# Conditioned transformer block, gated scan, coupled oscillator integration and block-routed MLP

A Trainium2 kernel in raw Bass, and a series of changes to it. Each change is traced through the code, then its result is given.

The kernel runs one conditioned attention and feed-forward block on 1024 tokens, then a gated recurrent scan, 32 four-stage oscillator steps and a top-4 block-masked MLP. Attention takes four passes of four heads; in each, TensorE fills two alternating PSUM banks, ScalarE empties them with a bias or a plain copy and takes the exponentials, VectorE does the rest of the softmax, and GpSimd spreads the transposed weights into the block-diagonal `ptx`. The semaphores `full` and `free` count fills and empties of each bank, 16 per bank and pass, and `proj_ready` and `proj_added` hand the output projection to the accumulator `acc`. In the oscillator loop VectorE forms the stages, ScalarE the tanh values, TensorE the coupling and GpSimd the term `bp`, ordered by `q_ready`, `p_ready`, `bp_ready` and `coupled`. The class `Own` counts each engine's own steps so that an engine can wait for its own earlier results.

## The inputs

The reference program's inputs, by name, type and shape:

~~~text
x: float32 [32, 32, 256]
cond_2048: float32 [32, 256]
L0_cond_ada_w: float32 [256, 1536]
L0_cond_ada_b: float32 [1536]
L0_cond_qkv_w: float32 [256, 6144]
L0_cond_qkv_b: float32 [6144]
L0_cond_out_w: float32 [2048, 256]
L0_cond_out_b: float32 [256]
L0_cond_ffn_w1: float32 [256, 1024]
L0_cond_ffn_b1: float32 [1024]
L0_cond_ffn_w2: float32 [1024, 256]
L0_cond_ffn_b2: float32 [256]
L0_attn_Wz: float32 [256, 256]
L0_attn_bz: float32 [256]
L0_attn_Wn: float32 [256, 256]
L0_attn_bn: float32 [256]
L0_cond2_coupling: float32 [256, 256]
L0_cond2_bias: float32 [256]
L0_ffn_Wr: float32 [16, 256]
L0_ffn_br: float32 [16]
L0_ffn_W1: float32 [1024, 256]
L0_ffn_W2: float32 [256, 1024]
~~~

## The kernel

This version passes the check below.

~~~python
from contextlib import ExitStack
import concourse.bass as bass
from concourse import mybir
ALU = mybir.AluOpType
ACT = mybir.ActivationFunctionType
F32 = mybir.dt.float32
F16 = mybir.dt.float16
BF16 = mybir.dt.bfloat16
AX_X = mybir.AxisListType.X
P = 128
B, T, D = 32, 32, 256
N = B * T
KB = D // P
H, DH = 16, 128
QUAD = 4
NQUAD = H // QUAD
HALF = N // 2
NH = N // HALF
G = N // P
NB4 = P // T
MLP = 4 * D
MB = MLP // P
NBLK, TOPK = 16, 4
LN_EPS = 1e-6
SCALE = float(DH) ** -0.5
DT, EPSILON, ALPHA, BETA, CLAMP = 0.01, 0.08, 0.7, 0.8, 20.0
STAGE_H = (0.5 * DT, 0.5 * DT, DT, DT / 6.0)
BIG = 3.0e38
VEC = {}
_at = 0
for _name, _n in (("ada_b", 12), ("q_b", H), ("k_b", H), ("v_b", H), ("out_b", KB), ("ffn_b1", MB), ("ffn_b2", KB),
                  ("bz", KB), ("bn", KB), ("c2_b", KB)):
    VEC[_name] = (_at, _at + _n)
    _at += _n
NVEC = _at
SHIFT1, SCALE1, GATE1, SHIFT2, SCALE2, GATE2 = range(6)
USE_PROJ = [0, 12, 18, 24]
USE_V = 4
USE_PV = [16, 22, 28, 30]
USES_PER_PASS = 32
def build(nc, xT, condT, ada_w, vecs, br, wqk, wv, wo, ffn_w1, ffn_w2, wzT, wnT, coupT, wrT, w1T, w2T, out):
    with ExitStack() as ctx:
        def sb(name, shape, dt=F32):
            return ctx.enter_context(nc.sbuf_tensor(name, shape, dt))
        def sem(name):
            return ctx.enter_context(nc.semaphore(name))
        bank = [ctx.enter_context(nc.psum_tensor(f"bank{i}", [P, 512], F32)) for i in range(2)]
        score = ctx.enter_context(nc.psum_tensor("score", [P, 2, 512], F32))
        proj = ctx.enter_context(nc.psum_tensor("proj", [P, KB * NH, 512], F32))
        x_sb = sb("x_sb", [P, KB, N])
        cond_sb = sb("cond_sb", [P, KB, B])
        adaw_sb = sb("adaw_sb", [P, KB, 6 * D])
        vec = sb("vec", [P, NVEC])
        br_sb = sb("br_sb", [P, NBLK])
        wqk_sb = sb("wqk_sb", [P, QUAD, KB, 2, DH])
        wv_sb = sb("wv_sb", [P, KB, QUAD * DH])
        wo_sb = sb("wo_sb", [P, QUAD, D])
        f1_sb = sb("f1_sb", [P, KB, MLP])
        f2_sb = sb("f2_sb", [P, MB, D])
        wz_sb = sb("wz_sb", [P, KB, D])
        wn_sb = sb("wn_sb", [P, KB, D])
        coup_sb = sb("coup_sb", [P, KB, D])
        coup_rest = sb("coup_rest", [P, KB, D])
        coup_parts = [sb(f"coup_part{i}", [P, KB, D], BF16) for i in range(3)]
        wr_sb = sb("wr_sb", [P, KB, NBLK])
        w1_sb = sb("w1_sb", [P, KB, MLP])
        w2_sb = sb("w2_sb", [P, MB, D])
        ones = sb("ones", [P, P])
        ident = sb("ident", [P, P], BF16)
        ada = sb("ada", [P, 6, KB, B])
        centred = sb("centred", [P, KB, HALF])
        square = sb("square", [P, KB, HALF])
        var = sb("var", [P, HALF])
        std = sb("std", [P, HALF])
        rstd = sb("rstd", [P, HALF])
        x1 = sb("x1", [P, KB, N])
        big = sb("big", [P, 2 * 4096])
        qk_sb = big[:, 0:4096].rearrange("p (r w n) -> p r w n", r=2, w=2)
        v_sb = big[:, 4096:8192].rearrange("p (g n) -> p g n", g=G)
        hid = big[:, :].rearrange("p (m n) -> p m n", m=MB)
        ao_sb = sb("ao_sb", [P, QUAD, N])
        smax = sb("smax", [P, G])
        ssum = sb("ssum", [P, G])
        srec = sb("srec", [P, G])
        sc = sb("sc", [P, G, T])
        pe_ = sb("pe_", [P, G, T])
        pn = sb("pn", [P, G, T])
        pt = sb("pt", [P, G, T])
        ptx = sb("ptx", [P, G, P])
        acc = sb("acc", [P, KB, N])
        hb = sb("hb", [P, 2 * KB])
        tz = sb("tz", [P, HALF])
        nn_ = sb("nn_", [P, HALF])
        nneg = square[:, 0]
        tn = sb("tn", [P, HALF])
        npos = sb("npos", [P, HALF])
        za = sb("za", [P, HALF])
        zb = square[:, 1]
        drive = sb("drive", [P, KB, N])
        dbias = sb("dbias", [P, T, KB * B])
        qst = sb("qst", [P, 4, KB * B])
        pst = sb("pst", [P, 4, KB * B])
        trace = wqk_sb[:].rearrange("p j k w d -> p (j k w d)").rearrange("p (k t b) -> p k t b", k=KB, t=T)
        th16 = sb("th16", [P, KB * B], F16)
        th32 = sb("th32", [P, KB * B])
        thlo = sb("thlo", [P, KB * B], F16)
        sq = sb("sq", [P, KB * B])
        cub = sb("cub", [P, KB * B])
        base = sb("base", [P, KB * B])
        qd = sb("qd", [P, 2, KB * B])
        pc = sb("pc", [P, 2, KB * B])
        bp = sb("bp", [P, KB * B])
        rp = sb("rp", [P, KB * B])
        qsum = sb("qsum", [P, KB * B])
        psum_ = sb("psum_", [P, KB * B])
        qn = sb("qn", [P, KB * B])
        lg = sb("lg", [P, G, NBLK + TOPK])
        top8 = sb("top8", [P, G, 8])
        lgr = sb("lgr", [P, G, NBLK + TOPK])
        mask = sb("mask", [P, G, NBLK], BF16)
        maskx = ao_sb[:].rearrange("p j n -> p (j n)").bitcast(BF16).rearrange("p (g n) -> p g n", g=G)
        osb = x1
        def v_(name, j=None):
            a, b = VEC[name]
            return vec[:, a:b] if j is None else vec[:, a + j:a + j + 1]
        x_loaded = sem("x_loaded")
        small_loaded = sem("small_loaded")
        late_loaded = sem("late_loaded")
        qk_loaded = [sem(f"qk_loaded{j}") for j in range(QUAD)]
        v_loaded = sem("v_loaded")
        o_loaded = sem("o_loaded")
        ones_ready = sem("ones_ready")
        ident_ready = sem("ident_ready")
        ada_summed = sem("ada_summed")
        ada_ready = sem("ada_ready")
        mean_ready = sem("mean_ready")
        var_ready = sem("var_ready")
        centred_ready = sem("centred_ready")
        square_ready = sem("square_ready")
        var_copied = sem("var_copied")
        rstd_ready = sem("rstd_ready")
        x1_ready = sem("x1_ready")
        dve_step = sem("dve_step")
        pool_step = sem("pool_step")
        act_step = sem("act_step")
        full = [sem(f"full{i}") for i in range(2)]
        free = [sem(f"free{i}") for i in range(2)]
        scores_ready = sem("scores_ready")
        shifted = sem("shifted")
        exp_ready = sem("exp_ready")
        pt_ready = sem("pt_ready")
        ptx_ready = sem("ptx_ready")
        weights_used = [sem(f"weights_used{j}") for j in range(QUAD)]
        v_weights_used = sem("v_weights_used")
        proj_ready = sem("proj_ready")
        proj_added = sem("proj_added")
        coup_ready = sem("coup_ready")
        hid_ready = sem("hid_ready")
        x3_ready = sem("x3_ready")
        gate_in = sem("gate_in")
        gate_th = sem("gate_th")
        z_ready = sem("z_ready")
        z_used = sem("z_used")
        tn_ready = sem("tn_ready")
        drive_ready = sem("drive_ready")
        q_ready = sem("q_ready")
        th16_ready = sem("th16_ready")
        th32_ready = sem("th32_ready")
        lo_ready = sem("lo_ready")
        coupled = sem("coupled")
        p_ready = sem("p_ready")
        bp_ready = sem("bp_ready")
        logits_ready = sem("logits_ready")
        mask_ready = sem("mask_ready")
        maskb_ready = sem("maskb_ready")
        maskb_used = sem("maskb_used")
        gelu_ready = sem("gelu_ready")
        h_ready = sem("h_ready")
        out_ready = sem("out_ready")
        stored = sem("stored")
        AFTER = NQUAD * USES_PER_PASS
        USE_F1 = [AFTER, AFTER + MB + KB]
        USE_GRU = [AFTER + 2 * (MB + KB) + 2 * KB * h for h in range(NH)]
        USE_G1 = [AFTER + 2 * (MB + KB) + 2 * KB * NH + (MB + KB) * h for h in range(NH)]
        def bank_of(use):
            return use % 2
        def count_of(use, start=0):
            return start * (USES_PER_PASS // 2) + use // 2 + 1
        NPAR = USES_PER_PASS // 2
        class Own:
            def __init__(self, eng, semaphore):
                self.eng, self.sem, self.n, self.base = eng, semaphore, 0, 0
            def step(self, ins):
                ins.then_inc(self.sem, 1)
                self.n += 1
            def wait(self):
                self.eng.wait_ge(self.sem, self.base + self.n)
        block = ctx.enter_context(nc.Block())
        @block.sync
        def _(sp):
            sp.dma_start(x_sb[:, :, 0:HALF], xT[:, :, 0:HALF]).then_inc(x_loaded, 16)
            sp.dma_start(x_sb[:, :, HALF:N], xT[:, :, HALF:N]).then_inc(x_loaded, 16)
            for j in range(QUAD):
                sp.dma_start(wqk_sb[:, j], wqk[j]).then_inc(qk_loaded[j], 16)
            sp.dma_start(wv_sb[:], wv[0]).then_inc(v_loaded, 16)
            sp.dma_start(wo_sb[:], wo[:, 0:QUAD]).then_inc(o_loaded, 16)
            with sp.Fori(0, NQUAD - 1) as i:
                for j in range(QUAD):
                    sp.wait_ge(weights_used[j], i + 1)
                    sp.dma_start(wqk_sb[:, j], wqk[bass.ds(i * QUAD + QUAD + j, 1)].rearrange("a p k w d -> (a p) k w d")
                                 ).then_inc(qk_loaded[j], 16)
                    if j == 0:
                        sp.wait_ge(v_weights_used, i + 1)
                        sp.dma_start(wv_sb[:], wv[bass.ds(i + 1, 1)].rearrange("a p k n -> (a p) k n")
                                     ).then_inc(v_loaded, 16)
                sp.wait_ge(proj_ready, i + 1)
                sp.dma_start(wo_sb[:], wo[:, bass.ds(i * QUAD + QUAD, QUAD)]).then_inc(o_loaded, 16)
            for h in range(NH):
                for ob in range(KB):
                    sp.wait_ge(out_ready, h * KB + ob + 1)
                    sp.dma_start(out[:, ob, h * HALF:(h + 1) * HALF], osb[:, ob, h * HALF:(h + 1) * HALF]
                                 ).then_inc(stored, 16)
            sp.wait_ge(stored, 16 * KB * NH)
        @block.gpsimd
        def _(pool):
            own = Own(pool, pool_step)
            nc.gpsimd.memset(ones[:], 1.0 / D).then_inc(ones_ready, 1)
            own.step(nc.gpsimd.memset(ident[:], 0.0))
            own.wait()
            nc.gpsimd.affine_select(out=ident[:], in_=ident[:], compare_op=ALU.not_equal, fill=1.0, base=0,
                                    pattern=[[-1, P]], channel_multiplier=1).then_inc(ident_ready, 1)
            own.step(nc.gpsimd.memset(ptx[:], 0.0))
            own.wait()
            with pool.Fori(0, NQUAD) as i:
                for j in range(QUAD):
                    pool.wait_ge(pt_ready, i * QUAD + j + 1)
                    for q in range(NB4):
                        s = slice(q * T, (q + 1) * T)
                        nc.gpsimd.tensor_copy(ptx[s, :, s], pt[s]).then_inc(ptx_ready, 1)
            with pool.Fori(0, T) as t:
                for s in range(3):
                    hs = STAGE_H[s]
                    pool.wait_ge(p_ready, t * 4 + s + 1)
                    own.base = 2 + t * 3
                    nc.gpsimd.tensor_scalar(bp[:], pst[:, s], -BETA * hs * EPSILON, hs * EPSILON * ALPHA,
                                            ALU.mult, ALU.add).then_inc(pool_step, 1)
                    pool.wait_ge(pool_step, t * 3 + s + 1 + own.n)
                    nc.gpsimd.tensor_tensor(bp[:], bp[:], pst[:, 0], ALU.add).then_inc(bp_ready, 1)
        @block.scalar
        def _(act):
            own = Own(act, act_step)
            act.dma_start(cond_sb[:], condT).then_inc(small_loaded, 16)
            act.dma_start(adaw_sb[:], ada_w).then_inc(small_loaded, 16)
            act.dma_start(vec[:], vecs).then_inc(small_loaded, 16)
            for dst, src in ((br_sb, br), (f1_sb, ffn_w1), (f2_sb, ffn_w2), (wz_sb, wzT), (wn_sb, wnT),
                             (coup_sb, coupT), (wr_sb, wrT), (w1_sb, w1T), (w2_sb, w2T)):
                act.dma_start(dst[:], src).then_inc(late_loaded, 16)
            def squares(n):
                act.wait_ge(centred_ready, n + 1)
                nc.scalar.activation(square[:], centred[:], ACT.Square).then_inc(square_ready, 1)
            def roots(n):
                act.wait_ge(var_copied, n + 1)
                nc.scalar.activation(std[:], var[:], ACT.Sqrt).then_inc(rstd_ready, 1)
            squares(0)
            roots(0)
            squares(1)
            roots(1)
            with act.Fori(0, NQUAD) as i:
                def empty(use, dst, bias=None):
                    act.wait_ge(full[bank_of(use)], i * NPAR + count_of(use))
                    src = bank[bank_of(use)][:]
                    if bias is None:
                        ins = nc.scalar.activation(dst, src, ACT.Copy)
                    else:
                        ins = nc.scalar.activation(dst, src, ACT.Identity, bias=bias)
                    ins.then_inc(free[bank_of(use)], 1)
                def head_bias(name, j):
                    return vec[:, bass.ds(i * QUAD + (VEC[name][0] + j), 1)]
                def empty_proj(j, k):
                    w, h = k // NH, k % NH
                    empty(USE_PROJ[j] + k, qk_sb[:, j % 2, w, h * HALF:(h + 1) * HALF],
                          head_bias(("q_b", "k_b")[w], j))
                def empty_pv(j):
                    for h in range(NH):
                        empty(USE_PV[j] + h, ao_sb[:, j, h * HALF:(h + 1) * HALF], head_bias("v_b", j))
                def exps(j):
                    act.wait_ge(shifted, i * (QUAD * NB4) + NB4 * (j + 1))
                    nc.scalar.activation(pe_[:], sc[:], ACT.Exp, scale=SCALE).then_inc(exp_ready, 1)
                for k in range(4):
                    empty_proj(0, k)
                for g in range(G):
                    empty(USE_V + g, v_sb[:, g])
                    if g == 2:
                        exps(0)
                for j in range(QUAD):
                    if j + 1 < QUAD:
                        for k in range(4):
                            empty_proj(j + 1, k)
                            if k == 1 and j >= 1:
                                exps(j)
                    else:
                        exps(j)
                    empty_pv(j)
            def empty(use, dst, func, bias=0.0, scale=1.0):
                act.wait_ge(full[bank_of(use)], count_of(use))
                nc.scalar.activation(dst, bank[bank_of(use)][:], func, bias=bias, scale=scale
                                     ).then_inc(free[bank_of(use)], 1)
            for h in range(NH):
                squares(NH + h)
                roots(NH + h)
            for h in range(NH):
                for m in range(MB):
                    if h == 0 and m == 0:
                        act.wait_ge(proj_ready, NQUAD)
                    empty(USE_F1[h] + m, hid[:, m, h * HALF:(h + 1) * HALF], ACT.Gelu, bias=v_("ffn_b1", m))
            act.wait_ge(coup_ready, 1)
            n = 0
            for h in range(NH):
                for ob in range(KB):
                    use = USE_GRU[h] + 2 * ob
                    if n:
                        act.wait_ge(z_used, n)
                    empty(use, tz[:], ACT.Tanh, bias=hb[:, ob:ob + 1], scale=0.5)
                    empty(use + 1, nn_[:], ACT.Identity, bias=v_("bn", ob))
                    act.wait_ge(gate_in, n + 1)
                    nc.scalar.activation(tn[:], nneg, ACT.Tanh, scale=0.5).then_inc(tn_ready, 1)
                    n += 1
            with act.Fori(0, T) as t:
                for s in range(4):
                    act.wait_ge(q_ready, t * 4 + s + 1)
                    nc.scalar.activation(th16[:], qst[:, s], ACT.Tanh).then_inc(th16_ready, 1)
                    nc.scalar.activation(th32[:], qst[:, s], ACT.Tanh).then_inc(th32_ready, 1)
            for h in range(NH):
                for m in range(MB):
                    empty(USE_G1[h] + m, hid[:, m, h * HALF:(h + 1) * HALF], ACT.Gelu)
        @block.tensor
        def _(pe):
            def mm(dst, lhsT, rhs, start, stop, **kw):
                return nc.tensor.matmul(dst, lhsT, rhs, start=start, stop=stop, **kw)
            pe.wait_ge(small_loaded, 48)
            pe.wait_ge(ones_ready, 1)
            for c in range(6 * KB):
                for k in range(KB):
                    last = mm(score[:, 0, c * B:(c + 1) * B], adaw_sb[:, k, c * P:(c + 1) * P], cond_sb[:, k],
                              k == 0, k == KB - 1)
            last.then_inc(ada_summed, 1)
            def mean_of(src, n):
                h = n % NH
                for k in range(KB):
                    last = mm(proj[:, h], ones[:], src[:, k, h * HALF:(h + 1) * HALF], k == 0, k == KB - 1)
                last.then_inc(mean_ready, 1)
            def var_of(n):
                pe.wait_ge(square_ready, n + 1)
                for k in range(KB):
                    last = mm(proj[:, NH + n % NH], ones[:], square[:, k], k == 0, k == KB - 1)
                last.then_inc(var_ready, 1)
            pe.wait_ge(x_loaded, 32)
            for h in range(NH):
                mean_of(x_sb, h)
            for h in range(NH):
                var_of(h)
            pe.wait_ge(x1_ready, NH)
            with pe.Fori(0, NQUAD) as i:
                def fill(use):
                    pe.wait_ge(free[bank_of(use)], i * NPAR + count_of(use))
                    return bank[bank_of(use)]
                def taken(use):
                    pe.wait_ge(free[bank_of(use)], i * NPAR + count_of(use) + 1)
                def project(j):
                    pe.wait_ge(qk_loaded[j], i * 16 + 16)
                    for w in range(2):
                        for h in range(NH):
                            use = USE_PROJ[j] + w * NH + h
                            dst = fill(use)
                            for k in range(KB):
                                last = mm(dst[:], wqk_sb[:, j, k, w], x1[:, k, h * HALF:(h + 1) * HALF],
                                          k == 0, k == KB - 1)
                                if j == 1 and w == 0 and h == 0 and k == 0:
                                    last.then_inc(v_weights_used, 1)
                            last.then_inc(full[bank_of(use)], 1)
                def scores(j):
                    taken(USE_PROJ[j] + 2)
                    taken(USE_PROJ[j] + 3)
                    for g in range(G):
                        last = mm(score[:, g // 4, (g % 4) * P:(g % 4 + 1) * P], qk_sb[:, j % 2, 0, g * P:(g + 1) * P],
                                  qk_sb[:, j % 2, 1, g * P:(g + 1) * P], True, True)
                        if g == 0:
                            last.then_inc(weights_used[j], 1)
                    last.then_inc(scores_ready, 1)
                def values():
                    pe.wait_ge(v_loaded, i * 16 + 16)
                    for g in range(G):
                        use = USE_V + g
                        dst = fill(use)
                        for k in range(KB):
                            last = mm(dst[:], x1[:, k, g * P:(g + 1) * P], wv_sb[:, k], k == 0, k == KB - 1)
                        last.then_inc(full[bank_of(use)], 1)
                def mix(j):
                    if j == 0:
                        taken(USE_V + G - 2)
                        taken(USE_V + G - 1)
                    pe.wait_ge(ptx_ready, i * (QUAD * NB4) + NB4 * (j + 1))
                    for h in range(NH):
                        use = USE_PV[j] + h
                        dst = fill(use)
                        for g in range(4 * h, 4 * h + 4):
                            last = mm(dst[:, (g % 4) * P:(g % 4 + 1) * P], v_sb[:, g, j * DH:(j + 1) * DH],
                                      ptx[:, g], True, True)
                        last.then_inc(full[bank_of(use)], 1)
                def out_project(j):
                    taken(USE_PV[j])
                    taken(USE_PV[j] + 1)
                    if j == 0:
                        pe.wait_ge(o_loaded, i * 16 + 16)
                        pe.wait_ge(proj_added, i * (KB * NH) + KB * NH)
                    for ob in range(KB):
                        for h in range(NH):
                            last = mm(proj[:, ob * NH + h], wo_sb[:, j, ob * P:(ob + 1) * P],
                                      ao_sb[:, j, h * HALF:(h + 1) * HALF], j == 0, j == QUAD - 1,
                                      skip_group_check=True)
                    if j == QUAD - 1:
                        last.then_inc(proj_ready, 1)
                project(0)
                scores(0)
                values()
                for j in range(QUAD):
                    if j + 1 < QUAD:
                        project(j + 1)
                    mix(j)
                    if j + 1 < QUAD:
                        scores(j + 1)
                    if j == 1:
                        out_project(0)
                    if j == 2:
                        out_project(1)
                        out_project(2)
                out_project(QUAD - 1)
            def fill(use):
                pe.wait_ge(free[bank_of(use)], count_of(use))
                return bank[bank_of(use)]
            def product(use, weights, rhs, nk):
                dst = fill(use)
                for k in range(nk):
                    last = mm(dst[:], weights(k), rhs(k), k == 0, k == nk - 1)
                last.then_inc(full[bank_of(use)], 1)
            pe.wait_ge(proj_added, KB * NH * (NQUAD + 1) + 1)
            for h in range(NH):
                mean_of(acc, NH + h)
            for h in range(NH):
                var_of(NH + h)
            pe.wait_ge(late_loaded, 9 * 16)
            for h in range(NH):
                s = slice(h * HALF, (h + 1) * HALF)
                pe.wait_ge(x1_ready, NH + h + 1)
                for m in range(MB):
                    product(USE_F1[h] + m, lambda k: f1_sb[:, k, m * P:(m + 1) * P], lambda k: x1[:, k, s], KB)
                for b in range(2):
                    pe.wait_ge(free[b], count_of(USE_F1[h] + MB - 2 + b) + 1)
                for ob in range(KB):
                    product(USE_F1[h] + MB + ob, lambda k: f2_sb[:, k, ob * P:(ob + 1) * P], lambda k: hid[:, k, s], MB)
            for h in range(NH):
                s = slice(h * HALF, (h + 1) * HALF)
                pe.wait_ge(x3_ready, (h + 1) * KB)
                for ob in range(KB):
                    for w, weights in enumerate((wz_sb, wn_sb)):
                        product(USE_GRU[h] + 2 * ob + w, lambda k: weights[:, k, ob * P:(ob + 1) * P],
                                lambda k: acc[:, k, s], KB)
            with pe.Fori(0, T) as t:
                for s in range(4):
                    dst = score[:, 0]
                    pe.wait_ge(th16_ready, t * 4 + s + 1)
                    first = True
                    for parts, src, ready in ((coup_parts, th16, None), (coup_parts[0:2], thlo, lo_ready)):
                        if ready is not None:
                            pe.wait_ge(ready, t * 4 + s + 1)
                        for part in parts:
                            for ob in range(KB):
                                for k in range(KB):
                                    last = mm(dst[:, ob * B:(ob + 1) * B], part[:, k, ob * P:(ob + 1) * P],
                                              src[:, k * B:(k + 1) * B], first, False, skip_group_check=True)
                                    first = False
                    last.then_inc(coupled, 1)
            flat = trace.rearrange("p k t b -> p k (t b)")
            pe.wait_ge(q_ready, 4 * T + 1)
            for g in range(G):
                for k in range(KB):
                    last = mm(score[:, 1, g * NBLK:(g + 1) * NBLK], flat[:, k, g * P:(g + 1) * P], wr_sb[:, k],
                              k == 0, k == KB - 1)
            last.then_inc(logits_ready, 1)
            n = 0
            for h in range(NH):
                s = slice(h * HALF, (h + 1) * HALF)
                for m in range(MB):
                    product(USE_G1[h] + m, lambda k: w1_sb[:, k, m * P:(m + 1) * P], lambda k: flat[:, k, s], KB)
                    if h == 0 and m == 0:
                        pe.wait_ge(mask_ready, G)
                    if n >= 4:
                        pe.wait_ge(maskb_used, n - 3)
                    for g in range(4):
                        last = mm(proj[:, n % 4, g * P:(g + 1) * P], maskx[:, 4 * h + g, m * P:(m + 1) * P],
                                  ident[:], True, True)
                    last.then_inc(maskb_ready, 1)
                    n += 1
                pe.wait_ge(h_ready, (h + 1) * MB)
                for ob in range(KB):
                    product(USE_G1[h] + MB + ob, lambda k: w2_sb[:, k, ob * P:(ob + 1) * P], lambda k: hid[:, k, s], MB)
        @block.vector
        def _(dve):
            own = Own(dve, dve_step)
            V = nc.vector
            for b in range(2):
                V.memset(sq[:, b:b + 1], 0.0).then_inc(free[b], 1)
            for k in range(KB * NH):
                V.memset(smax[:, k:k + 1], 0.0).then_inc(proj_added, 1)
            own.step(V.memset(acc[:], 0.0))
            own.step(V.memset(lg[:, :, NBLK:], BIG))
            dve.wait_ge(small_loaded, 48)
            dve.wait_ge(ada_summed, 1)
            own.step(V.tensor_tensor(
                ada[:].rearrange("p a k b -> p (a k) b"), score[:, 0, 0:12 * B].rearrange("p (a b) -> p a b", b=B),
                v_("ada_b").unsqueeze(2).broadcast_to([P, 12, B]), ALU.add))
            own.wait()
            for c in (SCALE1, SCALE2):
                own.step(V.tensor_scalar(ada[:, c], ada[:, c], 1.0, None, ALU.add))
            def mod(c, k, h):
                nb = HALF // T
                return ada[:, c, k, h * nb:(h + 1) * nb].unsqueeze(2).broadcast_to([P, nb, T])
            def tok(ap):
                return ap.rearrange("p (b t) -> p b t", t=T)
            def norm(src, n, shift, scale):
                h = n % NH
                s = slice(h * HALF, (h + 1) * HALF)
                dve.wait_ge(mean_ready, n + 1)
                if n:
                    dve.wait_ge(square_ready, n)
                for k in range(KB):
                    last = V.tensor_tensor(centred[:, k], src[:, k, s], proj[:, h], ALU.subtract)
                    if k < KB - 1:
                        own.step(last)
                last.then_inc(centred_ready, 1)
                dve.wait_ge(var_ready, n + 1)
                V.tensor_scalar(var[:], proj[:, NH + h], LN_EPS, None, ALU.add).then_inc(var_copied, 1)
                dve.wait_ge(rstd_ready, n + 1)
                own.step(V.reciprocal(rstd[:], std[:]))
                own.wait()
                own.step(V.tensor_tensor(std[:], rstd[:], rstd[:], ALU.mult))
                own.wait()
                own.step(V.scalar_tensor_tensor(std[:], std[:], -0.5, var[:], ALU.mult, ALU.mult))
                own.wait()
                own.step(V.scalar_tensor_tensor(rstd[:], std[:], 1.5, rstd[:], ALU.add, ALU.mult))
                own.wait()
                for k in range(KB):
                    own.step(V.tensor_tensor(x1[:, k, s], centred[:, k], rstd[:], ALU.mult))
                own.wait()
                for k in range(KB):
                    own.step(V.tensor_tensor(tok(x1[:, k, s]), tok(x1[:, k, s]), mod(scale, k, h), ALU.mult))
                own.wait()
                for k in range(KB):
                    last = V.tensor_tensor(tok(x1[:, k, s]), tok(x1[:, k, s]), mod(shift, k, h), ALU.add)
                    if k < KB - 1:
                        own.step(last)
                last.then_inc(x1_ready, 1)
            dve.wait_ge(x_loaded, 32)
            for h in range(NH):
                norm(x_sb, h, SHIFT1, SCALE1)
            own.wait()
            STEPS = QUAD * (NB4 + 3)
            start = own.n
            s8 = score[:].rearrange("p a (g s) -> p (a g) s", g=4)
            with dve.Fori(0, NQUAD) as i:
                own.n, own.base = 0, i * STEPS + start
                for j in range(QUAD):
                    dve.wait_ge(scores_ready, i * QUAD + j + 1)
                    for q in range(NB4):
                        s = slice(q * T, (q + 1) * T)
                        own.step(V.tensor_reduce(smax[s], s8[s, :, s], AX_X, ALU.max))
                    own.wait()
                    for q in range(NB4):
                        s = slice(q * T, (q + 1) * T)
                        V.tensor_tensor(sc[s], s8[s, :, s], smax[s].unsqueeze(2).broadcast_to([T, G, T]), ALU.subtract
                                        ).then_inc(shifted, 1)
                    dve.wait_ge(exp_ready, i * QUAD + j + 1)
                    own.step(V.tensor_reduce(ssum[:], pe_[:], AX_X, ALU.add))
                    own.wait()
                    own.step(V.reciprocal(srec[:], ssum[:]))
                    own.wait()
                    own.step(V.tensor_tensor(pn[:], pe_[:], srec[:].unsqueeze(2).broadcast_to([P, G, T]), ALU.mult))
                    own.wait()
                    V.transpose(pt[:].rearrange("p g t -> p (g t)"), pn[:].rearrange("p g t -> p (g t)")
                                ).then_inc(pt_ready, 1)
                assert own.n == STEPS
                dve.wait_ge(proj_ready, i + 1)
                for ob in range(KB):
                    for h in range(NH):
                        a = acc[:, ob, h * HALF:(h + 1) * HALF]
                        V.tensor_tensor(a, a, proj[:, ob * NH + h], ALU.add).then_inc(proj_added, 1)
            own.n, own.base = start + NQUAD * STEPS, 0
            dve.wait_ge(proj_added, KB * NH * (NQUAD + 1))
            def gated(dst, src, bias, gate, ob, h, also):
                own.step(V.tensor_scalar(dst, src, bias, None, ALU.add))
                own.wait()
                own.step(V.tensor_tensor(tok(dst), tok(dst), mod(gate, ob, h), ALU.mult))
                own.wait()
                return V.tensor_tensor(dst, dst, also, ALU.add)
            for ob in range(KB):
                for h in range(NH):
                    s = slice(h * HALF, (h + 1) * HALF)
                    last = gated(acc[:, ob, s], acc[:, ob, s], v_("out_b", ob), GATE1, ob, h, x_sb[:, ob, s])
                    if (ob, h) != (KB - 1, NH - 1):
                        own.step(last)
            last.then_inc(proj_added, 1)
            dve.wait_ge(proj_added, KB * NH * (NQUAD + 1) + 1)
            own.wait()
            for h in range(NH):
                norm(acc, NH + h, SHIFT2, SCALE2)
            dve.wait_ge(late_loaded, 9 * 16)
            own.step(V.tensor_copy(coup_parts[0][:], coup_sb[:]))
            own.wait()
            own.step(V.tensor_tensor(coup_rest[:], coup_sb[:], coup_parts[0][:], ALU.subtract))
            own.wait()
            own.step(V.tensor_copy(coup_parts[1][:], coup_rest[:]))
            own.wait()
            own.step(V.tensor_tensor(coup_parts[2][:], coup_rest[:], coup_parts[1][:], ALU.subtract))
            own.step(V.tensor_scalar(hb[:, 0:KB], v_("bz"), 0.5, None, ALU.mult))
            own.wait()
            V.memset(hb[:, KB:2 * KB], 0.0).then_inc(coup_ready, 1)
            def wait_full(use):
                dve.wait_ge(full[bank_of(use)], count_of(use))
            for h in range(NH):
                s = slice(h * HALF, (h + 1) * HALF)
                for ob in range(KB):
                    use = USE_F1[h] + MB + ob
                    wait_full(use)
                    tmp = centred[:, ob]
                    own.step(V.tensor_scalar(tmp, bank[bank_of(use)][:], v_("ffn_b2", ob), None, ALU.add))
                    own.wait()
                    V.tensor_tensor(tok(tmp), tok(tmp), mod(GATE2, ob, h), ALU.mult).then_inc(free[bank_of(use)], 1)
                    dve.wait_ge(free[bank_of(use)], count_of(use) + 1)
                    V.tensor_tensor(acc[:, ob, s], acc[:, ob, s], tmp, ALU.add).then_inc(x3_ready, 1)
            n = 0
            for h in range(NH):
                s = slice(h * HALF, (h + 1) * HALF)
                for ob in range(KB):
                    use = USE_GRU[h] + 2 * ob
                    dve.wait_ge(free[bank_of(use)], count_of(use) + 1)
                    own.step(V.tensor_scalar(za[:], tz[:], -0.5, 0.5, ALU.mult, ALU.add))
                    own.step(V.tensor_scalar(zb, tz[:], 0.5, 0.5, ALU.mult, ALU.add))
                    dve.wait_ge(free[bank_of(use + 1)], count_of(use + 1) + 1)
                    V.tensor_scalar(nneg, nn_[:], 0.0, None, ALU.min).then_inc(gate_in, 1)
                    own.step(V.tensor_scalar(npos[:], nn_[:], 0.0, 0.5, ALU.max, ALU.add))
                    dve.wait_ge(tn_ready, n + 1)
                    own.wait()
                    own.step(V.scalar_tensor_tensor(npos[:], tn[:], 0.5, npos[:], ALU.mult, ALU.add))
                    own.wait()
                    own.step(V.tensor_tensor(zb, zb, npos[:], ALU.mult))
                    own.wait()
                    a0, b0 = tok(za[:])[:, :, 0:1], tok(zb)[:, :, 0:1]
                    own.step(V.scalar_tensor_tensor(b0, a0, 0.5, b0, ALU.mult, ALU.add))
                    own.wait()
                    own.step(V.memset(a0, 0.0))
                    own.wait()
                    own.step(V.tensor_tensor_scan(npos[:], za[:], zb, 0.0, ALU.mult, ALU.add))
                    own.wait()
                    V.tensor_tensor(drive[:, ob, s], x_sb[:, ob, s], npos[:], ALU.add).then_inc(z_used, 1)
                    dve.wait_ge(z_used, n + 1)
                    n += 1
            for ob in range(KB):
                own.step(V.tensor_scalar(dbias[:, :, ob * B:(ob + 1) * B],
                                         drive[:, ob].rearrange("p (b t) -> p t b", t=T), v_("c2_b", ob), None, ALU.add))
            own.step(V.tensor_copy(pst[:, 0], cond_sb[:].rearrange("p k b -> p (k b)")))
            own.wait()
            V.tensor_copy(qst[:, 0], cond_sb[:].rearrange("p k b -> p (k b)")).then_inc(q_ready, 1)
            dve.wait_ge(q_ready, 1)
            H1, H2, H6 = STAGE_H[0], STAGE_H[2], STAGE_H[3]
            RK = 31
            start = own.n
            with dve.Fori(0, T) as t:
                own.n, own.base = 0, t * RK + start
                d_t = dbias[:, bass.ds(t, 1)].rearrange("p a c -> p (a c)")
                V.memset(psum_[:, 0:1], 0.0).then_inc(p_ready, 1)
                own.step(V.scalar_tensor_tensor(qd[:, 0], d_t, H1, qst[:, 0], ALU.mult, ALU.add))
                own.step(V.scalar_tensor_tensor(qd[:, 1], d_t, H2, qst[:, 0], ALU.mult, ALU.add))
                own.wait()
                own.step(V.scalar_tensor_tensor(rp[:], pst[:, 0], -H1, qd[:, 0], ALU.mult, ALU.add))
                for s in range(4):
                    hs = STAGE_H[s]
                    own.step(V.tensor_tensor(sq[:], qst[:, s], qst[:, s], ALU.mult))
                    if s == 3:
                        own.step(V.scalar_tensor_tensor(qsum[:], qst[:, 3], 1.0 / 3.0, qsum[:], ALU.mult, ALU.add))
                    own.wait()
                    own.step(V.scalar_tensor_tensor(cub[:], sq[:], -3.0, qst[:, s], ALU.add, ALU.mult))
                    if s == 3:
                        own.step(V.scalar_tensor_tensor(rp[:], pst[:, 3], -H6, qsum[:], ALU.mult, ALU.add))
                    dve.wait_ge(th32_ready, t * 4 + s + 1)
                    V.tensor_tensor(thlo[:], th32[:], th16[:], ALU.subtract).then_inc(lo_ready, 1)
                    own.wait()
                    own.step(V.scalar_tensor_tensor(base[:], cub[:], -hs / 3.0, rp[:], ALU.mult, ALU.add))
                    own.wait()
                    if s < 3:
                        dve.wait_ge(bp_ready, t * 3 + s + 1)
                        V.scalar_tensor_tensor(pst[:, s + 1], qst[:, s], hs * EPSILON, bp[:], ALU.mult, ALU.add
                                               ).then_inc(p_ready, 1)
                        dve.wait_ge(p_ready, t * 4 + s + 2)
                        if s < 2:
                            own.step(V.scalar_tensor_tensor(rp[:], pst[:, s + 1], -STAGE_H[s + 1], qd[:, s], ALU.mult,
                                                            ALU.add))
                        dve.wait_ge(coupled, t * 4 + s + 1)
                        V.scalar_tensor_tensor(qst[:, s + 1], score[:, 0, 0:KB * B], hs, base[:], ALU.mult, ALU.add
                                               ).then_inc(q_ready, 1)
                        dve.wait_ge(q_ready, t * 4 + s + 2)
                        if s == 0:
                            own.step(V.tensor_tensor(qsum[:], qst[:, 1], qst[:, 0], ALU.subtract))
                            own.step(V.tensor_tensor(psum_[:], pst[:, 1], pst[:, 0], ALU.subtract))
                        if s == 1:
                            own.step(V.scalar_tensor_tensor(qsum[:], qst[:, 2], 2.0, qsum[:], ALU.mult, ALU.add))
                            own.step(V.scalar_tensor_tensor(psum_[:], pst[:, 2], 2.0, psum_[:], ALU.mult, ALU.add))
                            own.wait()
                            own.step(V.tensor_scalar(qsum[:], qsum[:], 1.0 / 3.0, None, ALU.mult))
                            own.step(V.tensor_scalar(psum_[:], psum_[:], 1.0 / 3.0, H6 * EPSILON * ALPHA, ALU.mult,
                                                     ALU.add))
                            own.wait()
                            own.step(V.scalar_tensor_tensor(qsum[:], d_t, H6, qsum[:], ALU.mult, ALU.add))
                        if s == 2:
                            own.step(V.scalar_tensor_tensor(psum_[:], pst[:, 3], 1.0 / 3.0 - H6 * EPSILON * BETA,
                                                            psum_[:], ALU.mult, ALU.add))
                    else:
                        own.step(V.scalar_tensor_tensor(psum_[:], qst[:, 3], H6 * EPSILON, psum_[:], ALU.mult, ALU.add))
                        own.wait()
                        own.step(V.tensor_scalar(pst[:, 0], psum_[:], CLAMP, -CLAMP, ALU.min, ALU.max))
                        dve.wait_ge(coupled, t * 4 + 4)
                        own.step(V.scalar_tensor_tensor(qn[:], score[:, 0, 0:KB * B], H6, base[:], ALU.mult, ALU.add))
                        own.wait()
                        own.step(V.tensor_scalar(trace[:, :, bass.ds(t, 1), :].rearrange("p k a b -> p (k a) b"),
                                                 qn[:].rearrange("p (k b) -> p k b", k=KB), CLAMP, -CLAMP,
                                                 ALU.min, ALU.max))
                        V.tensor_scalar(qst[:, 0], qn[:], CLAMP, -CLAMP, ALU.min, ALU.max).then_inc(q_ready, 1)
                        dve.wait_ge(q_ready, t * 4 + 5)
                        own.wait()
                assert own.n == RK, own.n
            own.n, own.base = start + T * RK, 0
            dve.wait_ge(logits_ready, 1)
            own.step(V.tensor_tensor(lg[:, :, 0:NBLK], score[:, 1, 0:G * NBLK].rearrange("p (g c) -> p g c", g=G),
                                     br_sb[:].unsqueeze(1).broadcast_to([P, G, NBLK]), ALU.add))
            own.wait()
            for g in range(G):
                own.step(V.max(top8[:, g], lg[:, g]))
            own.wait()
            for g in range(G):
                own.step(V.match_replace(lgr[:, g], top8[:, g], lg[:, g], -BIG))
            own.wait()
            own.step(V.tensor_scalar(mask[:], lgr[:, :, 0:NBLK], -BIG, None, ALU.is_equal))
            own.wait()
            for g in range(G):
                V.tensor_copy(maskx[:, g].rearrange("p (c r) -> p c r", c=NBLK),
                              mask[:, g].unsqueeze(2).broadcast_to([P, NBLK, MLP // NBLK])).then_inc(mask_ready, 1)
            n = 0
            for h in range(NH):
                s = slice(h * HALF, (h + 1) * HALF)
                for m in range(MB):
                    use = USE_G1[h] + m
                    dve.wait_ge(free[bank_of(use)], count_of(use) + 1)
                    dve.wait_ge(maskb_ready, n + 1)
                    V.tensor_tensor(hid[:, m, s], hid[:, m, s], proj[:, n % 4], ALU.mult).then_inc(h_ready, 1)
                    n += 1
                    dve.wait_ge(h_ready, n)
                    V.memset(smax[:, 0:1], 0.0).then_inc(maskb_used, 1)
                for ob in range(KB):
                    use = USE_G1[h] + MB + ob
                    wait_full(use)
                    V.tensor_tensor(osb[:, ob, s].rearrange("p (t b) -> p t b", b=B),
                                    bank[bank_of(use)][:].rearrange("p (t b) -> p t b", b=B),
                                    drive[:, ob].rearrange("p (b t) -> p t b", t=T)[:, h * T // 2:(h + 1) * T // 2],
                                    ALU.add).then_inc(out_ready, 1)
                    if h == 0:
                        dve.wait_ge(out_ready, ob + 1)
                        V.memset(smax[:, 1:2], 0.0).then_inc(free[bank_of(use)], 1)
def kernel(**inputs):
    import numpy as np
    import concourse.bacc as bacc
    from concourse.bass_utils import run_bass_kernel_spmd
    a = {k: np.asarray(v) for k, v in inputs.items()}
    def rows(w, *shape):
        return w.reshape(-1, P, *w.shape[1:]).swapaxes(0, 1).reshape(P, -1, *(shape or w.shape[1:]))
    def column(v):
        return v.reshape(-1, P).T
    qkv = a["L0_cond_qkv_w"].reshape(KB, P, 3, H, DH)
    arrays = {
        "xT": rows(a["x"].transpose(2, 0, 1).reshape(D, N)),
        "condT": rows(a["cond_2048"].T),
        "ada_w": rows(a["L0_cond_ada_w"]),
        "vecs": np.concatenate([column(v) for v in (
            a["L0_cond_ada_b"], *a["L0_cond_qkv_b"].reshape(3, -1), a["L0_cond_out_b"], a["L0_cond_ffn_b1"],
            a["L0_cond_ffn_b2"], a["L0_attn_bz"], a["L0_attn_bn"], a["L0_cond2_bias"])], axis=1),
        "br": np.repeat(a["L0_ffn_br"][None], P, axis=0),
        "wqk": qkv[:, :, 0:2].transpose(3, 1, 0, 2, 4),
        "wv": qkv[:, :, 2].reshape(KB, P, NQUAD, QUAD * DH).transpose(2, 1, 0, 3),
        "wo": a["L0_cond_out_w"].reshape(H, DH, D).transpose(1, 0, 2),
        "ffn_w1": rows(a["L0_cond_ffn_w1"]),
        "ffn_w2": rows(a["L0_cond_ffn_w2"]),
        "wzT": rows(a["L0_attn_Wz"].T),
        "wnT": rows(a["L0_attn_Wn"].T),
        "coupT": rows(a["L0_cond2_coupling"].T),
        "wrT": rows(a["L0_ffn_Wr"].T),
        "w1T": rows(a["L0_ffn_W1"].T),
        "w2T": rows(a["L0_ffn_W2"].T),
    }
    arrays = {k: np.ascontiguousarray(v) for k, v in arrays.items()}
    nc = bacc.Bacc("TRN2", target_bir_lowering=False, num_devices=1)
    args = [nc.dram_tensor(k, v.shape, mybir.dt.from_np(v.dtype), kind="ExternalInput").ap() for k, v in arrays.items()]
    out = nc.dram_tensor("out_0_dram", (P, KB, N), F32, kind="ExternalOutput").ap()
    build(nc, *args, out)
    r = run_bass_kernel_spmd(nc, [arrays], core_ids=[0])
    got = r.results[0]["out_0_dram"].reshape(P, KB, T, B)
    return np.ascontiguousarray(got.transpose(3, 2, 1, 0).reshape(B, T, D))
~~~

## The check

Each version is built for the chip and then run in the instruction-level simulator with its race detector on. The run must end, and the outputs must be finite and agree with the reference within bounds. A version can fail by a data race (a PSUM bank conflict among them), a semaphore race, a deadlock, NaN or inf, wrong values, a read of memory that it has not written, or a refusal by the build. The simulator fills memory that was never written with NaN and refuses most reads of bytes that still belong to an earlier tile.

## Change 1, to the kernel above

~~~diff
--- before.py
+++ after.py
@@ -79,6 +79,7 @@
         v_sb = big[:, 4096:8192].rearrange("p (g n) -> p g n", g=G)
         hid = big[:, :].rearrange("p (m n) -> p m n", m=MB)
         ao_sb = sb("ao_sb", [P, QUAD, N])
+        pass_b = sb("pass_b", [P, 3, QUAD])
         smax = sb("smax", [P, G])
         ssum = sb("ssum", [P, G])
         srec = sb("srec", [P, G])
@@ -108,7 +109,8 @@
         cub = sb("cub", [P, KB * B])
         base = sb("base", [P, KB * B])
         qd = sb("qd", [P, 2, KB * B])
-        pc = sb("pc", [P, 2, KB * B])
+        pc = sb("pc", [P, KB * B])
+        pfac = sb("pfac", [P, 3, KB * B])
         bp = sb("bp", [P, KB * B])
         rp = sb("rp", [P, KB * B])
         qsum = sb("qsum", [P, KB * B])
@@ -236,16 +238,21 @@
                     pool.wait_ge(pt_ready, i * QUAD + j + 1)
                     for q in range(NB4):
                         s = slice(q * T, (q + 1) * T)
-                        nc.gpsimd.tensor_copy(ptx[s, :, s], pt[s]).then_inc(ptx_ready, 1)
+                        nc.gpsimd.tensor_tensor(ptx[s, :, s], pt[s], pt[s], ALU.max).then_inc(ptx_ready, 1)
+            for s in range(3):
+                own.step(nc.gpsimd.memset(pfac[:, s], -BETA * STAGE_H[s] * EPSILON))
+            own.wait()
+            start = own.n
             with pool.Fori(0, T) as t:
+                own.n, own.base = 0, t * 5 + start
                 for s in range(3):
-                    hs = STAGE_H[s]
                     pool.wait_ge(p_ready, t * 4 + s + 1)
-                    own.base = 2 + t * 3
-                    nc.gpsimd.tensor_scalar(bp[:], pst[:, s], -BETA * hs * EPSILON, hs * EPSILON * ALPHA,
-                                            ALU.mult, ALU.add).then_inc(pool_step, 1)
-                    pool.wait_ge(pool_step, t * 3 + s + 1 + own.n)
-                    nc.gpsimd.tensor_tensor(bp[:], bp[:], pst[:, 0], ALU.add).then_inc(bp_ready, 1)
+                    own.step(nc.gpsimd.tensor_tensor(bp[:], pst[:, s], pfac[:, s], ALU.mult))
+                    if s != 1:
+                        own.step(nc.gpsimd.tensor_scalar(pc[:], pst[:, 0], STAGE_H[s] * EPSILON * ALPHA, None, ALU.add))
+                    own.wait()
+                    nc.gpsimd.tensor_tensor(bp[:], bp[:], pc[:], ALU.add).then_inc(bp_ready, 1)
+                assert own.n == 5
         @block.scalar
         def _(act):
             own = Own(act, act_step)
@@ -275,7 +282,11 @@
                         ins = nc.scalar.activation(dst, src, ACT.Identity, bias=bias)
                     ins.then_inc(free[bank_of(use)], 1)
                 def head_bias(name, j):
-                    return vec[:, bass.ds(i * QUAD + (VEC[name][0] + j), 1)]
+                    return pass_b[:, ("q_b", "k_b", "v_b").index(name), j:j + 1]
+                for w, name in enumerate(("q_b", "k_b", "v_b")):
+                    nc.scalar.activation(pass_b[:, w], vec[:, bass.ds(i * QUAD + VEC[name][0], QUAD)], ACT.Copy
+                                         ).then_inc(act_step, 1)
+                act.wait_ge(act_step, i * 3 + 3)
                 def empty_proj(j, k):
                     w, h = k // NH, k % NH
                     empty(USE_PROJ[j] + k, qk_sb[:, j % 2, w, h * HALF:(h + 1) * HALF],
~~~

The change stages head biases in `pass_b` on the scalar engine, fills `ptx` with a self-maximum of `pt`, and rebuilds `bp` from `pfac` and `pc`. Two things are to be checked: whether `pc` holds the right sum, unread by an earlier add, whenever it is written or reused across stages, and whether the `pass_b` copies read a loaded `vec` and land before `head_bias` is used.

`pc` is written under `if s != 1:`, so at stages 0 and 2, as `pst[:, 0]` plus `STAGE_H[s] * EPSILON * ALPHA`. Stage 1 reuses it, and the first two entries of `STAGE_H` are both `0.5 * DT`. The stage 2 write follows `p_ready` 4t+3, which VectorE raises after waiting for `bp_ready` 3t+2, the add of stage 1. The sum is right and already read.

The copies follow `roots(1)`, whose `var_copied` comes after `dve.wait_ge(small_loaded, 48)`, so `vec` is loaded. `act.wait_ge(act_step, i * 3 + 3)` covers all three copies before `head_bias` is used.

`ptx` is filled by `nc.gpsimd.tensor_tensor(ptx[s, :, s], pt[s], pt[s], ALU.max)`, with `F32` inputs and output. For a floating-point output the Pool engine's two-tensor operation has only pow, add, subtract and mult. Maximum is not among them, so the build refuses the line. The next pass's copies also overwrite `pass_b` unordered against its last reads, but that race needs a running program, and the refusal comes first.

Verdict: the build refuses it.

Result: the version was refused by the build.

~~~text
AssertionError: tensor_tensor on nc.gpsimd: max with in0 dt.float32, in1 dt.float32 and out dt.float32 has no Pool-engine datapath: with a floating-point out the Pool engine runs only pow, or add, subtract and mult on floating-point inputs (neuron-cc: NCC_IBIR766 "the Pool engine only supports pow/add/subtract/mult for float TensorTensor", or NCC_IXCG966 / NCC_IXCG083 when in0 is a 32- or 64-bit integer); use nc.vector.tensor_tensor
  line 822, in kernel: build(nc, *args, out)
  line 226, in build: @block.gpsimd
  line 241, in _: nc.gpsimd.tensor_tensor(ptx[s, :, s], pt[s], pt[s], ALU.max).then_inc(ptx_ready, 1)
~~~

## Change 2, to the kernel above

~~~diff
--- before.py
+++ after.py
@@ -79,6 +79,7 @@
         v_sb = big[:, 4096:8192].rearrange("p (g n) -> p g n", g=G)
         hid = big[:, :].rearrange("p (m n) -> p m n", m=MB)
         ao_sb = sb("ao_sb", [P, QUAD, N])
+        pass_b = sb("pass_b", [P, 3, QUAD])
         smax = sb("smax", [P, G])
         ssum = sb("ssum", [P, G])
         srec = sb("srec", [P, G])
@@ -86,6 +87,7 @@
         pe_ = sb("pe_", [P, G, T])
         pn = sb("pn", [P, G, T])
         pt = sb("pt", [P, G, T])
+        unit = sb("unit", [P, G, T])
         ptx = sb("ptx", [P, G, P])
         acc = sb("acc", [P, KB, N])
         hb = sb("hb", [P, 2 * KB])
@@ -108,7 +110,8 @@
         cub = sb("cub", [P, KB * B])
         base = sb("base", [P, KB * B])
         qd = sb("qd", [P, 2, KB * B])
-        pc = sb("pc", [P, 2, KB * B])
+        pc = sb("pc", [P, KB * B])
+        pfac = sb("pfac", [P, 3, KB * B])
         bp = sb("bp", [P, KB * B])
         rp = sb("rp", [P, KB * B])
         qsum = sb("qsum", [P, KB * B])
@@ -230,22 +233,28 @@
             nc.gpsimd.affine_select(out=ident[:], in_=ident[:], compare_op=ALU.not_equal, fill=1.0, base=0,
                                     pattern=[[-1, P]], channel_multiplier=1).then_inc(ident_ready, 1)
             own.step(nc.gpsimd.memset(ptx[:], 0.0))
+            own.step(nc.gpsimd.memset(unit[:], 1.0))
             own.wait()
             with pool.Fori(0, NQUAD) as i:
                 for j in range(QUAD):
                     pool.wait_ge(pt_ready, i * QUAD + j + 1)
                     for q in range(NB4):
                         s = slice(q * T, (q + 1) * T)
-                        nc.gpsimd.tensor_copy(ptx[s, :, s], pt[s]).then_inc(ptx_ready, 1)
+                        nc.gpsimd.tensor_tensor(ptx[s, :, s], pt[s], unit[s], ALU.mult).then_inc(ptx_ready, 1)
+            for s in range(3):
+                own.step(nc.gpsimd.memset(pfac[:, s], -BETA * STAGE_H[s] * EPSILON))
+            own.wait()
+            start = own.n
             with pool.Fori(0, T) as t:
+                own.n, own.base = 0, t * 5 + start
                 for s in range(3):
-                    hs = STAGE_H[s]
                     pool.wait_ge(p_ready, t * 4 + s + 1)
-                    own.base = 2 + t * 3
-                    nc.gpsimd.tensor_scalar(bp[:], pst[:, s], -BETA * hs * EPSILON, hs * EPSILON * ALPHA,
-                                            ALU.mult, ALU.add).then_inc(pool_step, 1)
-                    pool.wait_ge(pool_step, t * 3 + s + 1 + own.n)
-                    nc.gpsimd.tensor_tensor(bp[:], bp[:], pst[:, 0], ALU.add).then_inc(bp_ready, 1)
+                    own.step(nc.gpsimd.tensor_tensor(bp[:], pst[:, s], pfac[:, s], ALU.mult))
+                    if s != 1:
+                        own.step(nc.gpsimd.tensor_scalar(pc[:], pst[:, 0], STAGE_H[s] * EPSILON * ALPHA, None, ALU.add))
+                    own.wait()
+                    nc.gpsimd.tensor_tensor(bp[:], bp[:], pc[:], ALU.add).then_inc(bp_ready, 1)
+                assert own.n == 5
         @block.scalar
         def _(act):
             own = Own(act, act_step)
@@ -275,7 +284,11 @@
                         ins = nc.scalar.activation(dst, src, ACT.Identity, bias=bias)
                     ins.then_inc(free[bank_of(use)], 1)
                 def head_bias(name, j):
-                    return vec[:, bass.ds(i * QUAD + (VEC[name][0] + j), 1)]
+                    return pass_b[:, ("q_b", "k_b", "v_b").index(name), j:j + 1]
+                for w, name in enumerate(("q_b", "k_b", "v_b")):
+                    nc.scalar.activation(pass_b[:, w], vec[:, bass.ds(i * QUAD + VEC[name][0], QUAD)], ACT.Copy
+                                         ).then_inc(act_step, 1)
+                act.wait_ge(act_step, i * 3 + 3)
                 def empty_proj(j, k):
                     w, h = k // NH, k % NH
                     empty(USE_PROJ[j] + k, qk_sb[:, j % 2, w, h * HALF:(h + 1) * HALF],
~~~

The change stages head biases in `pass_b` on the scalar engine, fills `ptx` by multiplying `pt` with `unit`, and rebuilds `bp` from `pfac` and `pc`. Two things are to be checked: whether the `pool_step` totals that `own.wait` demands match the increments issued in every step, and whether each `pass_b` copy follows the load of `vec` and every earlier read of `pass_b`.

Memsets of `ident`, `ptx` and `unit` make three steps on `pool_step`, and the three of `pfac` make six, so `start` is 6. Each trip of the `T` loop issues two steps at stage 0, one at stage 1 and two at stage 2. The waits ask for 5t+6 plus 2, 3 and 5, so totals and increments agree.

The copies follow `roots(1)`, and through `var_copied` also `dve.wait_ge(small_loaded, 48)`, so `vec` is loaded. The last readers in a pass are the two ACTIVATEs of `empty_pv(3)`, with `pass_b[:, 2, 3:4]` as bias. The next pass opens with the copies, and the third writes `pass_b[:, 2]`; `act.wait_ge(act_step, i * 3 + 3)` stands behind it. The Trainium skill, "ScalarE: Activation LUTs", states that back-to-back ACTIVATEs overlap, so queue order does not finish the read.

The second pass therefore writes `pass_b` in a race with that read. The `pfac` memsets, unordered behind the last `ptx` writes, are a second hazard, but they are issued only after all four passes.

Verdict: it fails with a data race.

Result: the version failed with a data race.

~~~text
RaceCondition: Single-core race (core 0)
WRITE(pass_b) without proper synchronization with prior op READ(pass_b) which is Activation instruction #55, but this WRITE is only synchronized with Activation instructions through #53.
Prior Instruction I-373 : ACT Activation wait:S[full1]>=R[Activation_tmp_366] out=[dt.float32@ao_sb_set+3584:[[4096, 128], [1, 512]]] in=[dt.float32@bank1_set:[[512, 128], [1, 512]], dt.float32@pass_b_set+11:[[12, 128], [1, 1]], 1, 0] func=ActivationFunctionType.Identity  update:S[free1]++1
Current Instruction I-262 : ACT Activation out=[dt.float32@pass_b_set+8:[[12, 128], [1, 4]]] in=[dt.float32@vec_set:R[Activation_tmp_260][[78, 128], [1, 4]], 0, 1, 0] func=ActivationFunctionType.Copy  update:S[act_step]++1
~~~

## Change 3, to the kernel above

~~~diff
--- before.py
+++ after.py
@@ -79,6 +79,7 @@
         v_sb = big[:, 4096:8192].rearrange("p (g n) -> p g n", g=G)
         hid = big[:, :].rearrange("p (m n) -> p m n", m=MB)
         ao_sb = sb("ao_sb", [P, QUAD, N])
+        pass_b = sb("pass_b", [P, 3, QUAD])
         smax = sb("smax", [P, G])
         ssum = sb("ssum", [P, G])
         srec = sb("srec", [P, G])
@@ -86,6 +87,7 @@
         pe_ = sb("pe_", [P, G, T])
         pn = sb("pn", [P, G, T])
         pt = sb("pt", [P, G, T])
+        unit = sb("unit", [P, G, T])
         ptx = sb("ptx", [P, G, P])
         acc = sb("acc", [P, KB, N])
         hb = sb("hb", [P, 2 * KB])
@@ -108,7 +110,8 @@
         cub = sb("cub", [P, KB * B])
         base = sb("base", [P, KB * B])
         qd = sb("qd", [P, 2, KB * B])
-        pc = sb("pc", [P, 2, KB * B])
+        pc = sb("pc", [P, KB * B])
+        pfac = sb("pfac", [P, 3, KB * B])
         bp = sb("bp", [P, KB * B])
         rp = sb("rp", [P, KB * B])
         qsum = sb("qsum", [P, KB * B])
@@ -145,6 +148,7 @@
         act_step = sem("act_step")
         full = [sem(f"full{i}") for i in range(2)]
         free = [sem(f"free{i}") for i in range(2)]
+        bias_ready = sem("bias_ready")
         scores_ready = sem("scores_ready")
         shifted = sem("shifted")
         exp_ready = sem("exp_ready")
@@ -230,22 +234,28 @@
             nc.gpsimd.affine_select(out=ident[:], in_=ident[:], compare_op=ALU.not_equal, fill=1.0, base=0,
                                     pattern=[[-1, P]], channel_multiplier=1).then_inc(ident_ready, 1)
             own.step(nc.gpsimd.memset(ptx[:], 0.0))
+            own.step(nc.gpsimd.memset(unit[:], 1.0))
             own.wait()
             with pool.Fori(0, NQUAD) as i:
                 for j in range(QUAD):
                     pool.wait_ge(pt_ready, i * QUAD + j + 1)
                     for q in range(NB4):
                         s = slice(q * T, (q + 1) * T)
-                        nc.gpsimd.tensor_copy(ptx[s, :, s], pt[s]).then_inc(ptx_ready, 1)
+                        nc.gpsimd.tensor_tensor(ptx[s, :, s], pt[s], unit[s], ALU.mult).then_inc(ptx_ready, 1)
+            for s in range(3):
+                own.step(nc.gpsimd.memset(pfac[:, s], -BETA * STAGE_H[s] * EPSILON))
+            own.wait()
+            start = own.n
             with pool.Fori(0, T) as t:
+                own.n, own.base = 0, t * 5 + start
                 for s in range(3):
-                    hs = STAGE_H[s]
                     pool.wait_ge(p_ready, t * 4 + s + 1)
-                    own.base = 2 + t * 3
-                    nc.gpsimd.tensor_scalar(bp[:], pst[:, s], -BETA * hs * EPSILON, hs * EPSILON * ALPHA,
-                                            ALU.mult, ALU.add).then_inc(pool_step, 1)
-                    pool.wait_ge(pool_step, t * 3 + s + 1 + own.n)
-                    nc.gpsimd.tensor_tensor(bp[:], bp[:], pst[:, 0], ALU.add).then_inc(bp_ready, 1)
+                    own.step(nc.gpsimd.tensor_tensor(bp[:], pst[:, s], pfac[:, s], ALU.mult))
+                    if s != 1:
+                        own.step(nc.gpsimd.tensor_scalar(pc[:], pst[:, 0], STAGE_H[s] * EPSILON * ALPHA, None, ALU.add))
+                    own.wait()
+                    nc.gpsimd.tensor_tensor(bp[:], bp[:], pc[:], ALU.add).then_inc(bp_ready, 1)
+                assert own.n == 5
         @block.scalar
         def _(act):
             own = Own(act, act_step)
@@ -275,7 +285,8 @@
                         ins = nc.scalar.activation(dst, src, ACT.Identity, bias=bias)
                     ins.then_inc(free[bank_of(use)], 1)
                 def head_bias(name, j):
-                    return vec[:, bass.ds(i * QUAD + (VEC[name][0] + j), 1)]
+                    return pass_b[:, ("q_b", "k_b", "v_b").index(name), j:j + 1]
+                act.wait_ge(bias_ready, i * 3 + 3)
                 def empty_proj(j, k):
                     w, h = k // NH, k % NH
                     empty(USE_PROJ[j] + k, qk_sb[:, j % 2, w, h * HALF:(h + 1) * HALF],
@@ -569,6 +580,9 @@
             s8 = score[:].rearrange("p a (g s) -> p (a g) s", g=4)
             with dve.Fori(0, NQUAD) as i:
                 own.n, own.base = 0, i * STEPS + start
+                for w, name in enumerate(("q_b", "k_b", "v_b")):
+                    V.tensor_scalar(pass_b[:, w], vec[:, bass.ds(i * QUAD + VEC[name][0], QUAD)], 1.0, None, ALU.mult
+                                    ).then_inc(bias_ready, 1)
                 for j in range(QUAD):
                     dve.wait_ge(scores_ready, i * QUAD + j + 1)
                     for q in range(NB4):
~~~

The change has the vector engine write head biases into `pass_b` under `bias_ready`, multiplies `pt` by `unit` into `ptx`, and rebuilds `bp` from `pfac` and `pc`. Two things are to be checked: whether the scalar engine has finished reading `pass_b` before the next pass overwrites it, and whether `pc` written at stage 0 is still correct when stage 1 adds it to `bp`.

Every read of `pass_b` is an `empty` with a bias, and each raises `free`. A bank takes 16 empties a pass, on top of 1 from the starting memset. `out_project(QUAD - 1)` waits through `taken(USE_PV[j])` and its neighbour for 16i+17 on both banks, then raises `proj_ready`. VectorE passes `dve.wait_ge(proj_ready, i + 1)` before the next pass, so the reads precede the rewrite.

`pc` at stage 0 is `pst[:, 0]` plus `STAGE_H[0] * EPSILON * ALPHA`. Stage 1 needs the same step, `0.5 * DT`, and `pst[:, 0]` changes only at stage 3, so the value is correct.

The pass loop ends with four `ptx` products of 32 partitions each, and the `pfac` memsets follow directly; `own.wait()` stands behind them and counts only `pool_step`. The Trainium skill, "GPSIMD Engine Reference", states that consecutive Pool instructions are no barrier between Q7 cores. Cores are dealt from an instruction's first partition: the q = 1 product gives partitions 32–47 to core 0, the 128-partition memset gives them to core 2. Two cores can write the same partitions at once, a race although `ptx` and `pfac` are different buffers.

Verdict: it fails with a data race.

Result: the version failed with a data race.

~~~text
RaceCondition: Serialization hazard (Pool instruction with Q7 core 0 writing SBUF partitions 32-47 then Pool instruction with Q7 core 2 writing SBUF partitions 32-47): the earlier instruction is Pool instruction #76 and engine Pool is only synchronized with Pool instructions through #74 when the current instruction issues; two Q7 cores both reading, or both writing, the same 16 SBUF partitions at the same time can corrupt data and hang the Pool engine (seen on trn2 hardware). Make the Pool engine wait for the earlier instruction's completion before it issues the current one.
Earlier instruction:
I-167 :  PL TensorTensor out=[dt.float32@ptx_set+32800:[[1024, 32], [128, 8], [1, 32]]] in=[dt.float32@pt_set+8192:[[256, 32], [1, 256]], dt.float32@unit_set+8192:[[256, 32], [1, 256]]] op=AluOpType.mult  update:S[ptx_ready]++1
Current instruction:
[cut]
~~~

## Change 4, to the kernel above

~~~diff
--- before.py
+++ after.py
@@ -79,6 +79,7 @@
         v_sb = big[:, 4096:8192].rearrange("p (g n) -> p g n", g=G)
         hid = big[:, :].rearrange("p (m n) -> p m n", m=MB)
         ao_sb = sb("ao_sb", [P, QUAD, N])
+        pass_b = sb("pass_b", [P, 3, QUAD])
         smax = sb("smax", [P, G])
         ssum = sb("ssum", [P, G])
         srec = sb("srec", [P, G])
@@ -86,6 +87,7 @@
         pe_ = sb("pe_", [P, G, T])
         pn = sb("pn", [P, G, T])
         pt = sb("pt", [P, G, T])
+        unit = sb("unit", [P, G, T])
         ptx = sb("ptx", [P, G, P])
         acc = sb("acc", [P, KB, N])
         hb = sb("hb", [P, 2 * KB])
@@ -108,7 +110,8 @@
         cub = sb("cub", [P, KB * B])
         base = sb("base", [P, KB * B])
         qd = sb("qd", [P, 2, KB * B])
-        pc = sb("pc", [P, 2, KB * B])
+        pc = sb("pc", [P, KB * B])
+        pfac = sb("pfac", [P, 3, KB * B])
         bp = sb("bp", [P, KB * B])
         rp = sb("rp", [P, KB * B])
         qsum = sb("qsum", [P, KB * B])
@@ -145,6 +148,7 @@
         act_step = sem("act_step")
         full = [sem(f"full{i}") for i in range(2)]
         free = [sem(f"free{i}") for i in range(2)]
+        bias_ready = sem("bias_ready")
         scores_ready = sem("scores_ready")
         shifted = sem("shifted")
         exp_ready = sem("exp_ready")
@@ -230,6 +234,9 @@
             nc.gpsimd.affine_select(out=ident[:], in_=ident[:], compare_op=ALU.not_equal, fill=1.0, base=0,
                                     pattern=[[-1, P]], channel_multiplier=1).then_inc(ident_ready, 1)
             own.step(nc.gpsimd.memset(ptx[:], 0.0))
+            own.step(nc.gpsimd.memset(unit[:], 1.0))
+            for s in range(3):
+                own.step(nc.gpsimd.memset(pfac[:, s], -BETA * STAGE_H[s] * EPSILON))
             own.wait()
             with pool.Fori(0, NQUAD) as i:
                 for j in range(QUAD):
@@ -275,7 +282,8 @@
                         ins = nc.scalar.activation(dst, src, ACT.Identity, bias=bias)
                     ins.then_inc(free[bank_of(use)], 1)
                 def head_bias(name, j):
-                    return vec[:, bass.ds(i * QUAD + (VEC[name][0] + j), 1)]
+                    return pass_b[:, ("q_b", "k_b", "v_b").index(name), j:j + 1]
+                act.wait_ge(bias_ready, i * 3 + 3)
                 def empty_proj(j, k):
                     w, h = k // NH, k % NH
                     empty(USE_PROJ[j] + k, qk_sb[:, j % 2, w, h * HALF:(h + 1) * HALF],
@@ -569,6 +577,9 @@
             s8 = score[:].rearrange("p a (g s) -> p (a g) s", g=4)
             with dve.Fori(0, NQUAD) as i:
                 own.n, own.base = 0, i * STEPS + start
+                for w, name in enumerate(("q_b", "k_b", "v_b")):
+                    V.tensor_scalar(pass_b[:, w], vec[:, bass.ds(i * QUAD + VEC[name][0], QUAD)], 1.0, None, ALU.mult
+                                    ).then_inc(bias_ready, 1)
                 for j in range(QUAD):
                     dve.wait_ge(scores_ready, i * QUAD + j + 1)
                     for q in range(NB4):
~~~

The change has the vector engine write head biases into `pass_b` under `bias_ready`, and adds `memset`s of `unit` and `pfac` that step `pool_step`, leaving the `bp` arithmetic unchanged. Two things are to be checked: whether the loop's wait on `pool_step` accounts for the added steps through `own.n`, and whether all reads of `pass_b` in one pass precede its rewriting in the next.

Six steps raise `pool_step` before the pass loop: the memsets of `ident`, `ptx` and `unit` and three of `pfac`. `own.wait()` asks for 6, so these memsets are complete before the first copy into `ptx`; `own.n` stays 6, because the oscillator loop's `tensor_scalar` increments `pool_step` directly. Through stage s of trip t, 6+3t+s+1 increments are issued, and `pool.wait_ge(pool_step, t * 3 + s + 1 + own.n)` asks for exactly that number. The first write of `bp` is therefore complete before the add reads it.

Three `tensor_scalar` writes raise `bias_ready` at the head of each pass, after `dve.wait_ge(small_loaded, 48)`, and ScalarE waits for `i * 3 + 3` before its first `empty`. Every biased `empty` raises `free`, 16 per bank and pass with the unbiased ones, over a starting 1. `out_project(QUAD - 1)` waits for 16i+17 on both banks, which is every empty of the pass, before its last matmul raises `proj_ready`. VectorE passes `dve.wait_ge(proj_ready, i + 1)` before the next pass's writes, so each read of `pass_b` is complete when its bytes change.

Verdict: it passes the check.

Result: the version passed the check.

## Change 5, to the kernel above

~~~diff
--- before.py
+++ after.py
@@ -79,6 +79,7 @@
         v_sb = big[:, 4096:8192].rearrange("p (g n) -> p g n", g=G)
         hid = big[:, :].rearrange("p (m n) -> p m n", m=MB)
         ao_sb = sb("ao_sb", [P, QUAD, N])
+        pass_b = sb("pass_b", [P, 3, QUAD])
         smax = sb("smax", [P, G])
         ssum = sb("ssum", [P, G])
         srec = sb("srec", [P, G])
@@ -275,7 +276,11 @@
                         ins = nc.scalar.activation(dst, src, ACT.Identity, bias=bias)
                     ins.then_inc(free[bank_of(use)], 1)
                 def head_bias(name, j):
-                    return vec[:, bass.ds(i * QUAD + (VEC[name][0] + j), 1)]
+                    return pass_b[:, ("q_b", "k_b", "v_b").index(name), j:j + 1]
+                for w, name in enumerate(("q_b", "k_b", "v_b")):
+                    nc.scalar.activation(pass_b[:, w], vec[:, bass.ds(i * QUAD + VEC[name][0], QUAD)], ACT.Copy
+                                         ).then_inc(act_step, 1)
+                act.wait_ge(act_step, i * 3 + 3)
                 def empty_proj(j, k):
                     w, h = k // NH, k % NH
                     empty(USE_PROJ[j] + k, qk_sb[:, j % 2, w, h * HALF:(h + 1) * HALF],
~~~

The change copies each pass's query, key and value biases from `vec` into `pass_b` on the scalar engine, and `head_bias` reads them there. Two things are to be checked: whether `vec` is loaded, by some chain of waits, before the first copy reads it, and whether the wait on `act_step` for `i * 3 + 3` covers all three copies before any `empty` reads `pass_b`.

`vec` comes by the third DMA counted on `small_loaded`, which reaches 48. VectorE passes `dve.wait_ge(small_loaded, 48)` before its first `norm`, and `squares(0)` on ScalarE waits for that norm's `centred_ready`. The copies come after `roots(1)`, so `vec` is loaded.

Each pass raises `act_step` three times, once per copy, and `act.wait_ge(act_step, i * 3 + 3)` stands ahead of the first `empty`. All three copies are complete before their pass reads them.

The opposite order decides. The pass ends with `empty_pv(3)`, uses 30 and 31, both reading `pass_b[:, 2, 3:4]` as bias. The next ACTIVATEs are the new pass's copies. The query and key columns are free, since `scores(3)` waited for uses 24 to 27 and `exps(3)` follows it through `shifted`. The third copy writes `pass_b[:, 2]` with the `act_step` wait still behind it. The Trainium skill, "ScalarE: Activation LUTs", states that back-to-back ACTIVATEs overlap, so issue order does not complete the read, and the write races with it.

Verdict: it fails with a data race.

Result: the version failed with a data race.

~~~text
RaceCondition: Single-core race (core 0)
WRITE(pass_b) without proper synchronization with prior op READ(pass_b) which is Activation instruction #55, but this WRITE is only synchronized with Activation instructions through #53.
Prior Instruction I-366 : ACT Activation wait:S[full1]>=R[Activation_tmp_359] out=[dt.float32@ao_sb_set+3584:[[4096, 128], [1, 512]]] in=[dt.float32@bank1_set:[[512, 128], [1, 512]], dt.float32@pass_b_set+11:[[12, 128], [1, 1]], 1, 0] func=ActivationFunctionType.Identity  update:S[free1]++1
Current Instruction I-255 : ACT Activation out=[dt.float32@pass_b_set+8:[[12, 128], [1, 4]]] in=[dt.float32@vec_set:R[Activation_tmp_253][[78, 128], [1, 4]], 0, 1, 0] func=ActivationFunctionType.Copy  update:S[act_step]++1
~~~
